# A change to a kernel

A Trainium2 kernel in raw Bass. Each change is traced through the code before it is run; then its result is given, and at the end why.

## The inputs

From the reference program:

~~~python
kernel_name = 'mk_flamingo_gated_d1_seqx_r4_5b9086'
~~~

The reference program's inputs, by name, type and shape:

~~~text
x: float32 [4, 512, 256]
ctx_1024: float32 [4, 512, 256]
g_xattn: float32 [1]
g_ffn: float32 [1]
L0_xattn_Wq: float32 [256, 256]
L0_xattn_bq: float32 [256]
L0_xattn_Wk: float32 [256, 256]
L0_xattn_bk: float32 [256]
L0_xattn_Wv: float32 [256, 256]
L0_xattn_bv: float32 [256]
L0_xattn_Wo: float32 [256, 256]
L0_xattn_bo: float32 [256]
L0_ffn_q_node_w: float32 [15, 256]
L0_ffn_q_node_b: float32 [15]
L0_ffn_q_w1: float32 [16, 256, 64]
L0_ffn_q_b1: float32 [16, 64]
L0_ffn_q_w2: float32 [16, 64, 256]
L0_ffn_q_b2: float32 [16, 256]
L0_ffn_k_node_w: float32 [15, 256]
L0_ffn_k_node_b: float32 [15]
L0_ffn_k_w1: float32 [16, 256, 64]
L0_ffn_k_b1: float32 [16, 64]
L0_ffn_k_w2: float32 [16, 64, 256]
L0_ffn_k_b2: float32 [16, 256]
L0_ffn_v_node_w: float32 [15, 256]
L0_ffn_v_node_b: float32 [15]
L0_ffn_v_w1: float32 [16, 256, 64]
L0_ffn_v_b1: float32 [16, 64]
L0_ffn_v_w2: float32 [16, 64, 256]
L0_ffn_v_b2: float32 [16, 256]
~~~

## The kernel

This version passes the check below. Parts that the changes do not touch are left out, as marked.

~~~python
import concourse.bass as bass
from concourse import mybir
from contextlib import ExitStack
F32 = mybir.dt.float32
BF16 = mybir.dt.bfloat16
I32 = mybir.dt.int32
ALU = mybir.AluOpType
ACT = mybir.ActivationFunctionType
AX = mybir.AxisListType
P = 128
B, S, D = 4, 512, 256
H, HD = 16, 16
TB = S // P
T = B * TB
KT = D // P
HG = 4
NG = H // HG
STRIP = 32
VW = HD + 1
VROW = H * VW + STRIP - VW
LEAVES, HID, DEPTH = 16, 64, 4
NODES = LEAVES - 1
SETS = 3
SLOTS = T + LEAVES - 1
NT = SETS * SLOTS
PAIRS = (SLOTS + 1) // 2
NP = SETS * PAIRS
EARLY = T - TB
GXSR = 3
ZERO_ROWS = SLOTS * P // 32
GXR = 4
YSR = 4
PR_RING = 4
PT_LAG, OUT_LAG = 3, 4
FIRST_Y = [42, 46]
Y_LAG = 3
EPS = 1e-5
MASKED = -1e30
LOWEST = -3.0e38
Q_PARTS = [0, 0, 0, 1, 1, 2]
K_PARTS = [0, 1, 2, 0, 1, 0]
ROWS = HD * len(Q_PARTS)
ROWS_MAX = ROWS + 3
WIDTH = [S - P * j for j in range(TB)]
START = [sum(WIDTH[:j]) for j in range(TB)]
SEEN = sum(WIDTH)
MAX_UNITS = [(0, [0, 1, 2, 3]), (1, [0, 1]), (1, [2, 3])] + [(i, [h]) for i in (2, 3) for h in range(HG)]
EXP_UNITS = [(j, [h]) for j in (0, 1) for h in range(HG)] + [(2, [0, 1]), (2, [2, 3]), (3, [0, 1, 2, 3])]
NU = len(MAX_UNITS)
assert NU == len(EXP_UNITS)
MAX_BANKS, EXP_BANKS = 2, 3
PV_LAG = 3
LOAD_LEAD = 3
WARM = {0: 10, 1: 6}
LEAD = 20
LN_STEPS = 14
ROUTE_STEPS = 9
NORM_AT = 16
CT_AT, XT_AT, Q_AT, K_AT = 17, 19, 22, 24
V_AT, AOT_AT, O_AT = 7, 11, 13
LN_AT, X2T_AT, NODE_AT = [None, 27, 16, 16], [None, None, 30, 28], [None, None, 34, 31]
RANK_AT = 37
X2T_LATE, NODE_LATE = 0, 2
X2T_STEP = 5
LN_PER_UNIT = 2
MINUS_AT = [13 - LEAD + 11 * n for n in range(1, 5)]
def build(nc, x, ctxt, g_x, g_f, wq, bq, wk, bk, wv, bv, wo, bo, trees, out):
# ... lines 68 to 70 left out
    parts_dram = nc.dram_tensor("parts_dram", (B, 2, 3, D, S), BF16, kind="Internal").ap()
    xs_dram = [nc.dram_tensor(f"xs_dram{s}", (SLOTS * P, D), F32, kind="Internal").ap() for s in range(SETS)]
    ys_dram = [nc.dram_tensor(f"ys_dram{s}", (SLOTS * P, D), F32, kind="Internal").ap() for s in range(SETS)]
    stack = ExitStack()
    with stack:
        def sb(name, shape, dt=F32):
            return stack.enter_context(nc.sbuf_tensor(name, shape, dt))
        def pb(name, shape, dt=F32):
            return stack.enter_context(nc.psum_tensor(name, shape, dt))
        def sem(name):
            return stack.enter_context(nc.semaphore(name))
        X = sb("X", [P, T, D])
        XS = sb("XS", [P, T, D])
        XT = sb("XT", [P, KT, S])
        CT = sb("CT", [P, KT, S])
        WQT = sb("WQT", [P, KT, D])
        WKT = sb("WKT", [P, KT, D])
        WVT = sb("WVT", [P, KT, D])
        WOT = sb("WOT", [P, KT, D])
        NODET = sb("NODET", [P, KT, SETS * NODES])
        B1T = sb("B1T", [2 * HID, SETS * LEAVES])
        Q32 = sb("Q32", [P, 4, S])
        PARTS = sb("PARTS", [P, 4, 3, S], BF16)
        QK = sb("QK", [P, 2, 2, H * S], BF16)
        VA = sb("VA", [P, 2, TB, VROW])
        PT = sb("PT", [P, 2, HG, SEEN])
        AT = sb("AT", [P, NG, S])
        OT = sb("OT", [P, 2, S])
# ... lines 99 to 122 left out
        MX = sb("MX", [P, 2, NG, TB, HG])
        MR = sb("MR", [P, 2, TB, HG])
        MP = sb("MP", [P, 2, TB, 3, HG], BF16)
        MT = sb("MT", [3 * HG, 2, S], BF16)
        SC = sb("SC", [P, T, SETS * NODES])
        POSI = sb("POSI", [P, T * SETS], I32)
        LEAFI = MX[:, :, :, :, :].rearrange("p n g t h -> p (n g t h)").bitcast(I32)[:, 0:NT]
        CX = [XS[:, TB * (B - 1):TB * B, :]] * (B - 1) + [Q32[:, 0:2, :].rearrange("p c (t d) -> p (c t) d", d=D)]
        pt0 = PT[:, 0, :, :].rearrange("p h s -> p (h s)")
        pt1 = PT[:, 1, :, :].rearrange("p h s -> p (h s)")
        RAW = [pt0[:, KT * D * n:KT * D * (n + 1)].rearrange("p (a d) -> p a d", a=KT) for n in range(4)]
        RAWN = pt1[0:SETS * NODES, 0:D]
        RAWB1 = pt1[0:SETS * LEAVES, D:D + 2 * HID]
        AOT = AT[:, 0:KT, :]
        AO = AT[:, KT:2 * KT, :].rearrange("p c (t d) -> p (c t) d", d=D)
        W1 = QK[:, 0, :, :].rearrange("p a n -> p (a n)").bitcast(F32)[:, 0:SETS * LEAVES * 2 * HID]
        W2 = [QK[:, 1, 0, :].bitcast(F32), QK[:, 1, 1, :].bitcast(F32), pt0[:, 0:LEAVES * D]]
        used = [0]
        def carve(region, cols, dt=F32):
            words = cols * (2 if dt == BF16 else 4) // 4
            used[0] += words
            part = region[:, used[0] - words:used[0]]
            return part if dt == F32 else part.bitcast(dt)
        vaf = VA[:, :, :, :].rearrange("p a t c -> p (a t c)")
        atf = AT[:, :, :].rearrange("p g s -> p (g s)")
        def va(n, t):
            return VA[:, n, t, 0:H * VW].rearrange("p (h c) -> p h c", c=VW)
        TS = T * SETS
        q32f = Q32[:, :, :].rearrange("p c s -> p (c s)")
        GO = carve(q32f, TS * NODES, BF16).rearrange("p (n k) -> p n k", k=NODES)
        LV = [carve(q32f, TS * 2 ** d, BF16).rearrange("p (n k) -> p n k", k=2 ** d) for d in (1, 2, 3, 4)]
        CUM = carve(q32f, TS * LEAVES, BF16)
        RKA = carve(q32f, EARLY * SETS * LEAVES)
        assert used[0] <= q32f.shape[1]
        used[0] = 0
        RKB = carve(atf, TB * SETS * LEAVES)
        OVER = carve(atf, TB * SETS * LEAVES)
        LEQ = carve(atf, SETS * SLOTS * 2 * LEAVES, BF16)
        LEAFF = carve(atf, SETS * SLOTS)
        assert used[0] <= atf.shape[1] and SLOTS % 2
        used[0] = 0
        GX = Q32[:, :, :].rearrange("p c s -> p (c s)").rearrange("p (n k d) -> p n k d", n=GXR, k=2)
        GXS = carve(pt1, GXSR * 2 * D).rearrange("p (n k a c) -> p n k a c", n=GXSR, k=2, a=2)
        W1S = carve(pt1, 2 * 2 * 2 * HID).rearrange("p (n k d) -> p n k d", n=2, k=2)
        HT = carve(pt1, 2 * 2 * P).rearrange("p (n k d) -> p n k d", n=2, k=2)
# ... lines 168 to 171 left out
        COUNT = carve(partsf, SETS * LEAVES, I32)
        PAGES = carve(partsf, SETS * LEAVES)
        MORE = carve(partsf, SETS * LEAVES)
        FIRST = carve(partsf, SETS * LEAVES)
        ROOM = carve(partsf, SETS * LEAVES)
        BACK = carve(partsf, SETS * LEAVES)
        STEP = carve(partsf, SETS * LEAVES)
        ENDS = carve(partsf, SETS * 2 * LEAVES)
        POSF = carve(partsf, TS)
        YS = carve(partsf, YSR * 2 * D).rearrange("p (n k d) -> p n k d", n=YSR, k=2)
        assert used[0] <= partsf.shape[1]
        YQ = [region[:, 0:T // 2 * D].rearrange("p (t d) -> p t d", d=D) for region in (vaf, atf)]
        YV = QK[:, 1, 0, :].bitcast(F32).rearrange("p (t d) -> p t d", t=T)
        def y_rows(s, t):
            return (YQ[t // (T // 2)][:, t % (T // 2), :], XS[:, t, :], YV[:, t, :])[s]
        YT = QK[:, 1, 1, :].bitcast(F32).rearrange("p (n s k c) -> p n s k c", n=2, s=2, k=KT)
        PR = Q32[:, :, :]
        PRT = QK[:, 0, 0, 0:4 * S].bitcast(F32).rearrange("p (n s) -> p n s", n=2)
# ... lines 190 to 198 left out
        def ps_y(i):
            return ps_a if i % 2 == 0 else ps_d
        def ps_xt(u):
            return ps_pv[:, :] if u % 2 == 0 else ps_exp[:, 2, :]
        def ps_prt(n):
            return ps_pv[:, :] if n % 2 == 0 else ps_exp[:, 2, :]
# ... lines 205 to 216 left out
        a_full, a_free = sem("a_full"), sem("a_free")
        d_full, d_free = sem("d_full"), sem("d_free")
# ... lines 219 to 229 left out
        exp_full, exp_free = sem("exp_full"), sem("exp_free")
# ... lines 231 to 233 left out
        xs_out = [sem(f"xs_out{s}") for s in range(SETS)]
# ... lines 235 to 237 left out
        w2_in = [sem(f"w2_in{n}") for n in range(SETS)]
        sel_ready, rank_full, pos_ready, leaf_ready = (
            sem(n) for n in ("sel_ready", "rank_full", "pos_ready", "leaf_ready"))
# ... lines 241 to 248 left out
        def front(b, names):
            return [(bank, (name, b, m)) for name in names for m, bank in enumerate("dd" if name == "v" else "ad")]
        def back(b):
            return [("a", ("aot", b, 0)), ("d", ("aot", b, 1)), ("a", ("o", b, 0)), ("d", ("o", b, 1))]
        def scores(b):
            return [("a", ("x2t", b, 0)), ("d", ("x2t", b, 1)), ("d", ("n", b, 0))]
# ... lines 255 to 279 left out
        turn = {}
# ... lines 281 to 287 left out
        def parts_done(b, c=3):
            return 2 * b + c // 2 + 1
        def claim(pe, what):
            if turn[what]:
                pe.wait_ge(emptied[bank_of[what]], turn[what])
            return scratch[bank_of[what]]
        def slots(p):
            first = SLOTS * (p // PAIRS) + 2 * (p % PAIRS)
            return [first] if p % PAIRS == PAIRS - 1 else [first, first + 1]
        def rows(p):
            first = 2 * P * (p % PAIRS)
            return slice(first, first + P * len(slots(p)))
        block = stack.enter_context(nc.Block())
        @block.sync
        def _(sp):
# ... lines 303 to 315 left out
            def bounce_out(b):
                for c in range(4):
                    sp.wait_ge(parts_dve if c % 2 else parts_ready, parts_done(b, c))
                    sp.dma_start(parts_dram[b, c // 2, :, P * (c % 2):P * (c % 2 + 1), :].rearrange("n p s -> p n s"),
                                 PARTS[:, c, :, :]).then_inc(parts_out[c // 2] if b else first_out[c % 2], 16)
            def first_bounce_in():
                for m in range(2):
                    sp.wait_ge(first_out[m], 32)
                    for s, used in enumerate((Q_PARTS, K_PARTS)):
                        for g, n in enumerate(used):
                            sp.dma_start(QK[g:ROWS:len(used), 0, s, H // 2 * S * m:H // 2 * S * (m + 1)].rearrange(
                                "p (h s) -> p h s", h=H // 2),
                                parts_dram[0, s, n, P * m:P * (m + 1), :].rearrange("(h p) s -> p h s", p=HD)
                                ).then_inc(first_in[m], 16)
            def bounce_in(b):
                if b >= 2:
                    sp.wait_ge(exp_full, NU * NG * (b - 1))
                for s, used in enumerate((Q_PARTS, K_PARTS)):
                    sp.wait_ge(parts_out[s], 32 * b)
                    for g, n in enumerate(used):
                        sp.dma_start(QK[g:ROWS:len(used), b % 2, s, :].rearrange("p (h s) -> p h s", h=H),
                                     parts_dram[b, s, n].rearrange("(h p) s -> p h s", p=HD)).then_inc(qk_in[b % 2], 16)
            def load_ctx(b):
                sp.wait_ge(a_full, turn["ct", b - 1, 0] + 1)
                sp.wait_ge(d_full, turn["ct", b - 1, 1] + 1)
                if b == B - 1:
                    sp.wait_ge(parts_ready, parts_done(b - 1))
                    sp.wait_ge(parts_dve, parts_done(b - 1))
                sp.dma_start(CX[b], cr[b]).then_inc(c_in[b], 16)
            def fill_rows(s):
                if s == 0:
                    sp.wait_ge(zero_ready, 1)
                each = ZERO_ROWS * D // P
                flat = xs_dram[s].rearrange("r d -> (r d)").rearrange("(p n e) -> p n e", p=P, e=each)
                n = SLOTS * P // ZERO_ROWS // 4
                for k in range(4):
                    sp.wait_ge(exp_full, NU * NG * s + 6 * k + 2)
                    sp.dma_start(flat[:, n * k:n * (k + 1), :],
                                 zeros[:, :].unsqueeze(1).to_broadcast([P, n, each])).then_inc(xs_zero[s], 16)
# ... lines 355 to 359 left out
            bounce_in(1)
            fill_rows(0)
            for b in range(B):
                if b + 2 < B:
                    bounce_out(b + 2)
                if b + 3 < B:
                    load_ctx(b + 3)
                if b + 2 < B:
                    bounce_in(b + 2)
                    fill_rows(b + 1)
                if b == B - 2:
                    sp.wait_ge(exp_full, NU * NG * (B - 1))
                    for s in range(SETS):
                        sp.dma_start(W1[:, LEAVES * 2 * HID * s:LEAVES * 2 * HID * (s + 1)].rearrange("p (l n) -> p l n", l=LEAVES),
                                     trees[s][2].rearrange("l (p j) h -> p l (j h)", j=2)).then_inc(w1_in, 16)
            for s in range(SETS):
                if s == 0:
                    sp.wait_ge(exp_full, NU * NG * B)
                if s == 2:
                    sp.wait_ge(pv_done, TB * NG * B)
                sp.dma_start(W2[s][0:HID, :].rearrange("p (l d) -> p l d", l=LEAVES),
                             trees[s][4].rearrange("l h d -> h l d")).then_inc(w2_in[s], 16)
                sp.dma_start(W2[s][HID + 1:P, :].rearrange("p (l d) -> p l d", l=LEAVES),
                             trees[s][4][:, 1:HID, :].rearrange("l h d -> h l d")).then_inc(w2_in[s], 16)
                sp.dma_start(W2[s][HID:HID + 1, :], trees[s][5].rearrange("(a l) d -> a (l d)", a=1)).then_inc(w2_in[s], 16)
            def load_rows(u):
                k = len(slots(u))
                if u == 0:
                    sp.wait_ge(pos_ready, 3)
                if u % PAIRS == 0:
                    sp.wait_ge(xs_out[u // PAIRS], 16 * T)
                if u >= GXR:
                    sp.wait_ge(xt_full, u - GXR + 1)
                sp.dma_start(GX[:, u % GXR, 0:k, :],
                             xs_dram[u // PAIRS][rows(u), :].rearrange("(k p) d -> p k d", p=P)
                             ).then_inc(gx_in[u % GXR], 16)
            for u in range(LOAD_LEAD):
                load_rows(u)
            for i in range(NP + GXR + 1):
                if i + LOAD_LEAD < NP:
                    load_rows(i + LOAD_LEAD)
                r = i - GXR - 1
                if r >= 0:
                    n = len(slots(r))
                    sp.wait_ge(y_free, r + 1)
                    sp.dma_start(ys_dram[r // PAIRS][rows(r), :].rearrange("(k p) d -> p k d", p=P),
                                 YS[:, r % YSR, 0:n, :]).then_inc(y_out[r % YSR], 16)
            for n in range(T):
                sp.wait_ge(out_ready, n + 1)
                sp.dma_start(outr[n // TB, :, n % TB, :], X[:, n, :]).then_inc(out_done, 16)
            sp.wait_ge(out_done, 16 * T)
        @block.gpsimd
        def _(pool):
            links = 0
            def link(ins):
                nonlocal links
                links += 1
                ins.then_inc(chain_pool, 1)
                pool.wait_ge(chain_pool, links)
            made = 0
            def const(ins):
                nonlocal made
                made += 1
                ins.then_inc(consts, 1)
                pool.wait_ge(consts, made)
            link(nc.gpsimd.memset(ident[:, :], 0.0))
            link(nc.gpsimd.affine_select(out=ident[:, :], in_=ident[:, :], compare_op=ALU.not_equal, fill=1.0,
# ... lines 427 to 444 left out
            def small(dst, src):
                pool.dma_start(dst, src).then_inc(small_in, 16)
            small(gates[:, 0:1], g_x.to_broadcast([P, 1]))
            small(gates[:, 1:2], g_f.to_broadcast([P, 1]))
            small(bvb[:, :], bv.rearrange("(a d) -> a d", a=1).to_broadcast([P, D]))
            for s in range(SETS):
                small(nbb[:, NODES * s:NODES * (s + 1)],
                      trees[s][1].rearrange("(a d) -> a d", a=1).to_broadcast([P, NODES]))
                pool.dma_start(RAWN[NODES * s:NODES * (s + 1), :], trees[s][0]).then_inc(node_in, 16)
                for k in range(2):
                    pool.dma_start(RAWB1[LEAVES * s:LEAVES * (s + 1), HID * k:HID * (k + 1)],
                                   trees[s][3]).then_inc(node_in, 16)
            small(bob[:, :], bo.rearrange("(a d) -> a d", a=1).to_broadcast([P, D]))
            def split(b):
                for c in (0, 2):
                    bank, what = ("a", "d")[c % 2], (("q", "k")[c // 2], b, c % 2)
                    pool.wait_ge(emptied[bank], turn[what] + 1)
                    link(nc.gpsimd.tensor_tensor(Q32[:, c, :], Q32[:, c, :], PARTS[:, c, 0, :], ALU.subtract))
                    link(nc.gpsimd.tensor_copy(PARTS[:, c, 1, :], Q32[:, c, :]))
                    nc.gpsimd.tensor_tensor(PARTS[:, c, 2, :], Q32[:, c, :], PARTS[:, c, 1, :],
                                            ALU.subtract).then_inc(parts_ready, 1)
                    pool.wait_ge(parts_ready, parts_done(b, c))
            split(0)
            split(1)
            nc.gpsimd.memset(zeros[:, :], 0.0).then_inc(zero_ready, 1)
            pool.wait_ge(small_in, 16 * SMALLS)
            pool.wait_ge(tanh_done, 1)
            nc.gpsimd.tensor_scalar(bob[:, :], bob[:, :], tg[:, 0:1], None, ALU.mult).then_inc(bob_ready, 1)
            pool.wait_ge(bob_ready, 1)
            for b in range(B):
                pool.wait_ge(xn_ready, XN1_TURN(b))
                xb = X[:, TB * b:TB * (b + 1), :]
                nc.gpsimd.tensor_tensor(xb, xb, bob[:, :].unsqueeze(1).to_broadcast([P, TB, D]), ALU.add).then_inc(xb_ready, 1)
                if b + 2 < B:
                    split(b + 2)
            def scatter(s, t):
                c = t * SETS + s
                if t == 0:
                    pool.wait_ge(xs_zero[s], 64)
                nc.gpsimd.indirect_dma_start(
                    out=xs_dram[s][:, :], out_offset=bass.IndirectOffsetOnAxis(ap=POSI[:, c:c + 1], axis=0),
                    in_=XS[:, t, :], in_offset=None).then_inc(xs_out[s], 16)
            pool.wait_ge(xn_ready, XN2_TURN(B - 2))
            pool.wait_ge(pos_ready, 1)
            for t in range(EARLY):
                scatter(0, t)
            pool.wait_ge(xn_ready, XN2_TURN(B - 1))
            pool.wait_ge(pos_ready, 2)
            for t in range(EARLY, T):
                scatter(0, t)
            pool.wait_ge(pos_ready, 3)
            for s in range(1, SETS):
                for t in range(T):
                    ahead = t // 2 - 2 if s == 1 else 10 + 3 * t // 4
                    if ahead > 0:
                        pool.wait_ge(h_full, ahead)
                    scatter(s, t)
            def stored(s):
                for n in range(YSR):
                    pool.wait_ge(y_out[n], 16 * len(range(n, PAIRS * (s + 1), YSR)))
            def gather_y(s, t):
                c = t * SETS + s
                nc.gpsimd.indirect_dma_start(
                    out=y_rows(s, t), out_offset=None, in_=ys_dram[s][:, :],
                    in_offset=bass.IndirectOffsetOnAxis(ap=POSI[:, c:c + 1], axis=0)).then_inc(u_in[s][t // TB], 16)
            pool.wait_ge(leaf_ready, 1)
            for s in range(2):
                stored(s)
                for t in range(T if s == 0 else 2 * TB):
                    pool.wait_ge(y_full, PAIRS * (s + 1) + 4 + t)
                    gather_y(s, t)
            stored(2)
            later = [(2, 0), (1, 2), (2, 1), (1, 3), (2, 2), (2, 3)]
            for m, (s, t) in enumerate((s, TB * b + t) for s, b in later for t in range(TB)):
                pool.wait_ge(s_full, 1 + m // 2)
                gather_y(s, t)
        @block.scalar
        def _(act):
# ... lines 523 to 525 left out
            def evac(what, dst, src, func=ACT.Copy, **kw):
                act.wait_ge(a_full, turn[what] + 1)
                nc.scalar.activation(dst, src, func, **kw).then_inc(a_free, 1)
            def evac_d(what, dst, src):
                act.wait_ge(d_full, turn[what] + 1)
                nc.scalar.activation(dst, src, ACT.Copy).then_inc(d_free, 1)
            wide = [ps[:, :].rearrange("p (a s) -> p a s", a=KT) for ps in (ps_a, ps_d)]
            def evac_parts(what, c, s):
                act.wait_ge(a_full, turn[what] + 1)
                nc.scalar.activation(Q32[:, c, :], ps_a[:, :], ACT.Identity, bias=bias[:, s, 0:1])
                nc.scalar.activation(PARTS[:, c, 0, :], ps_a[:, :], ACT.Identity, bias=bias[:, s, 0:1]
                                     ).then_inc(a_free, 1)
            def evac_xt(b):
                if b:
                    act.wait_ge(d_full, turn["k", b - 1, 1] + 1)
                evac(("xt", b, 0), XT[:, 0, :], ps_a[:, :])
            def evac_ct(b):
                if b:
                    act.wait_ge(d_full, turn["v", b - 1, 1] + 1)
                evac(("ct", b, 0), CT[:, 0, :], ps_a[:, :])
            def evac_q(b):
                if b == 0:
                    act.wait_ge(bias_done, 1)
                else:
                    act.wait_ge(parts_ready, parts_done(b - 1))
                    for n in range(2):
                        act.wait_ge(parts_out[n] if b > 1 else first_out[n], 32 * max(1, b - 1))
                evac_parts(("q", b, 0), 0, 0)
            def evac_k(b):
                evac_parts(("k", b, 0), 2, 1)
            def evac_minus_max(grp):
                if grp >= 2:
                    act.wait_ge(mt_in[grp % 2], 48 * (grp // 2))
                evac(("m", grp), MT[:, grp % 2, :], ps_a[0:3 * HG, 0:S // 2].bitcast(BF16))
            def load_minus_max(grp):
                b, hg = divmod(grp, NG)
                act.wait_ge(a_free, turn["m", grp] + 1)
                for n in range(3):
                    act.dma_start(QK[ROWS + n:ROWS + n + 1, b % 2, 0, HG * S * hg:HG * S * (hg + 1)].rearrange(
                        "p (h s) -> p h s", h=HG), MT[HG * n:HG * (n + 1), grp % 2, :]).then_inc(mt_in[grp % 2], 16)
            def evac_pv(b, hg):
                grp = NG * b + hg
                act.wait_ge(pv_done, TB * (grp + 1))
                if grp >= 2:
                    act.wait_ge(d_full, turn["t", (grp - 2) // NG, (grp - 2) % NG] + 1)
                nc.scalar.activation(OT[:, grp % 2, :], ps_pv[:, :], ACT.Copy).then_inc(ot_ready, 1)
            def evac_aot(b):
                if b:
                    act.wait_ge(d_full, turn["o", b - 1, 1] + 1)
                evac(("aot", b, 0), AOT[:, 0, :], ps_a[:, :])
# ... lines 576 to 592 left out
            for b in range(B):
                for hg in range(NG):
# ... lines 595 to 597 left out
                    for u, (j, heads) in enumerate(EXP_UNITS):
                        k = NU * grp + u
                        act.wait_ge(exp_full, k + 1)
                        w = WIDTH[j]
                        nc.scalar.activation(
# ... lines 603 to 630 left out
            evac(("x2t", B - 1, 0), XT[:, 0, :], ps_a[:, :])
            act.wait_ge(leaf_ready, 1)
            def evac_y(n):
                act.wait_ge(ta_full, n + 1)
                nc.scalar.activation(YT[:, n // 2 % 2, n % 2, 0, :], ps_exp[:, 0, :], ACT.Copy).then_inc(ta_free, 1)
# ... lines 636 to 673 left out
        def _(pe):
            pe.wait_ge(consts, 2)
            def transposes(what, srcs, idn=ident, dt=F32):
                ps = claim(pe, what)
                ps = ps[:, :] if dt == F32 else ps[:, :].bitcast(dt)
                at = 0
                for src in srcs:
                    k, m = src.shape[0], src.shape[1]
                    last = nc.tensor.transpose(ps[0:m, at:at + k], src, idn[0:k, 0:k])
                    at += k
                last.then_inc(filled[bank_of[what]], 1)
            def turn_w(n):
                pe.wait_ge(w_in[n], 16)
                transposes(("w", n), [RAW[n][:, a, P * k:P * (k + 1)] for k in range(KT) for a in range(KT)])
            def turn_x(b, halves=range(KT)):
                pe.wait_ge(xn_ready, XN1_TURN(b))
                for k in halves:
                    transposes(("xt", b, k), [XS[:, TB * b + t, P * k:P * (k + 1)] for t in range(TB)])
            def turn_ctx(b, halves=range(KT)):
                pe.wait_ge(c_in[b], 16)
                for k in halves:
                    transposes(("ct", b, k), [CX[b][:, t, P * k:P * (k + 1)] for t in range(TB)])
            def project(b, nm, wt, src, what, halves):
                for m in halves:
                    ps = claim(pe, (nm, b, m))
                    if m == 0:
                        pe.wait_ge(a_free, turn[what, b, 0] + 1)
                        pe.wait_ge(d_free, turn[what, b, 1] + 1)
                    for k in range(KT):
                        last = nc.tensor.matmul(ps[:, :], wt[:, k, P * m:P * (m + 1)], src[:, k, :],
                                                start=(k == 0), stop=(k == KT - 1))
                    last.then_inc(filled[bank_of[nm, b, m]], 1)
            def project_q(b, halves=range(KT)):
                project(b, "q", WQT, XT, "xt", halves)
            def project_k(b, halves=range(KT)):
                project(b, "k", WKT, CT, "ct", halves)
            def project_v(b, halves=range(2)):
                for u in halves:
                    ps = claim(pe, ("v", b, u))
                    for t in range(2):
                        for k in range(KT):
                            last = nc.tensor.matmul(ps[:, D * t:D * (t + 1)],
                                                    CT[:, k, P * (2 * u + t):P * (2 * u + t + 1)], WVT[:, k, :],
                                                    start=(k == 0), stop=(k == KT - 1))
                    last.then_inc(d_full, 1)
            def q_of(b, h, rows, lo, hi):
                return QK[0:rows, b % 2, 0, S * h + lo:S * h + hi]
            def k_of(b, h, rows, lo, hi):
                return QK[0:rows, b % 2, 1, S * h + lo:S * h + hi]
# ... lines 723 to 743 left out
            def exp_unit(b, n):
# ... lines 745 to 760 left out
                nc.tensor.matmul(ps[:, :, 0:P], identb[:, :], maskt[:, :].unsqueeze(1).to_broadcast([P, len(heads), P]),
                                 start=False, stop=True, skip_group_check=True).then_inc(exp_full, 1)
            def pv(b, hg, j):
                grp = NG * b + hg
                if hg == 0 and j == 0:
                    pe.wait_ge(d_free, turn["v", b, 1] + 1)
                if j == 0 and grp:
                    pe.wait_ge(ot_ready, grp)
# ... lines 769 to 776 left out
            def minus_max(grp):
                pe.wait_ge(mp_ready, grp + 1)
                transposes(("m", grp), [MP[:, grp % 2, t, :, :].rearrange("p n h -> p (n h)") for t in range(TB)], identb,
                           BF16)
            def by_token(b, hg):
                pe.wait_ge(ot_ready, NG * b + hg + 1)
                transposes(("t", b, hg), [OT[:, (NG * b + hg) % 2, P * j:P * (j + 1)] for j in range(TB)])
            def turn_ao(b):
                pe.wait_ge(d_free, turn["t", b, NG - 1] + 1)
                for k in range(KT):
                    transposes(("aot", b, k), [AO[:, t, P * k:P * (k + 1)] for t in range(TB)])
            def project_o(b, halves=range(2)):
                for u in halves:
                    ps = claim(pe, ("o", b, u))
                    if u == 0:
                        pe.wait_ge(a_free, turn["aot", b, 0] + 1)
                        pe.wait_ge(d_free, turn["aot", b, 1] + 1)
                    for t in range(2):
                        for k in range(KT):
                            last = nc.tensor.matmul(ps[:, D * t:D * (t + 1)],
                                                    AOT[:, k, P * (2 * u + t):P * (2 * u + t + 1)], WOT[:, k, :],
                                                    start=(k == 0), stop=(k == KT - 1))
                    last.then_inc(filled[bank_of["o", b, u]], 1)
            def hold(n):
                for _ in range(n):
                    nc.tensor.matmul(ps_max[:, 0, :], identb[:, :], onesb[:, :].unsqueeze(1).to_broadcast([P, TB, P]),
                                     start=True, stop=True)
            def second_norm_pe(b):
                if b == B - 1:
                    pe.wait_ge(a_free, turn["o", b, 0] + 1)
                    pe.wait_ge(d_free, turn["o", b, 1] + 1)
                else:
                    pe.wait_ge(xn_ready, XN2_TURN(b))
                rows_of = X if b == B - 1 else XS
                for k in range(KT):
                    transposes(("x2t", b, k), [rows_of[:, TB * b + t, P * k:P * (k + 1)] for t in range(TB)])
            def node_scores_pe(b):
                ps = claim(pe, ("n", b, 0))
                pe.wait_ge(a_free, turn["x2t", b, 0] + 1)
                pe.wait_ge(d_free, turn["x2t", b, 1] + 1)
                w = SETS * NODES
                for t in range(TB):
# ... lines 819 to 828 left out
            def ranks(ps, first, last):
                nc.tensor.matmul(ps, trib[:, :], sel[:, w * first:w * last], start=True, stop=False,
                                 skip_group_check=True)
                lo = 0 if first else 1
                nc.tensor.matmul(ps[:, w * lo:w * (last - first)], onesb[:, :],
                                 CUM[:, w * (first + lo - 1):w * (last - 1)], start=False, stop=True,
                                 skip_group_check=True)
            def early_ranks():
                pe.wait_ge(sel_ready, 1)
                pe.wait_ge(max_free, NU * NG * B)
                ranks(ps_max[:, 0, 0:T // 2 * w], 0, T // 2)
                ranks(ps_max[:, 1, 0:(EARLY - T // 2) * w], T // 2, EARLY)
                nc.tensor.matmul(ps_max[:, 1, (EARLY - T // 2) * w:(EARLY - T // 2 + 1) * w], onesb[:, :],
                                 CUM[:, w * (EARLY - 1):w * EARLY], start=True, stop=True,
                                 skip_group_check=True).then_inc(rank_full, 1)
# ... lines 844 to 849 left out
            turn_w(2)
            pe.wait_ge(a_free, turn["w", 2] + 1)
            project_v(0)
            turn_w(3)
# ... lines 854 to 914 left out
            by_token(B - 1, NG - 1)
            pe.wait_ge(pos_ready, 1)
            hold(2)
            turn_ao(B - 1)
            hold(3)
            project_o(B - 1)
            hold(4)
            second_norm_pe(B - 1)
            hold(3)
            node_scores_pe(B - 1)
            pe.wait_ge(exp_free, NU * NG * B)
            pe.wait_ge(sel_ready, 2)
            ranks(ps_exp[:, 0, 0:TB * w], EARLY, T)
            nc.tensor.matmul(ps_exp[:, 1, 0:w], onesb[:, :], CUM[:, w * (T - 1):w * T], start=True,
                             stop=True).then_inc(rank_full, 1)
            pe.wait_ge(w1_in, 48)
            pe.wait_ge(leaf_ready, 1)
            def turn_y(n):
                b, s = divmod(n, 2)
                pe.wait_ge(u_in[s][b], 16 * TB)
                for k in range(KT):
                    if n:
                        pe.wait_ge((ta_free, td_free)[k], n)
                    for t in range(TB):
                        last = nc.tensor.transpose(ps_exp[:, k, P * t:P * (t + 1)],
                                                   y_rows(s, TB * b + t)[:, P * k:P * (k + 1)], ident[:, :])
                    last.then_inc((ta_full, td_full)[k], 1)
            leaf = {}
            for i in range(NP + 2):
                if i < NP:
                    pe.wait_ge(gx_in[i % GXR], 16 * (i // GXR + 1))
                    if i >= 2:
# ... lines 947 to 972 left out
                if 0 <= r < NP:
                    for s in range(SETS):
                        if SLOTS * s in slots(r):
                            pe.wait_ge(w2_in[s], 48)
                    pe.wait_ge(ht_free, r + 1)
                    if r >= 2:
# ... lines 979 to 1020 left out
        def _(dve):
            links = 0
            def link(ins):
                nonlocal links
                links += 1
                ins.then_inc(chain_dve, 1)
                dve.wait_ge(chain_dve, links)
# ... lines 1028 to 1051 left out
            def normed(n):
                return nc.vector.tensor_scalar(XS[:, n, :], X[:, n, :], mv[:, n, 0:1], y0[:, n:n + 1],
                                               ALU.subtract, ALU.mult)
            def second_norm(b, step):
                if step < LN_STEPS:
                    row_stats(TB * b, TB * (b + 1), step)
                elif step < LN_STEPS + TB:
                    ins = normed(TB * b + step - LN_STEPS)
                    if step == LN_STEPS + TB - 1:
                        ins.then_inc(xn_ready, 1)
            def norm_in(b):
                if b == B - 1:
                    dve.wait_ge(a_full, turn["ct", b - 1, 0] + 1)
                    dve.wait_ge(d_full, turn["ct", b - 1, 1] + 1)
                for t in range(TB):
                    last = normed(TB * b + t)
                last.then_inc(xn_ready, 1)
            def evac(what, fn):
                dve.wait_ge(d_full, turn[what] + 1)
                fn().then_inc(d_free, 1)
            def copy(dst, src):
                return lambda: nc.vector.tensor_copy(dst, src)
            wide = ps_d[:, :].rearrange("p (a s) -> p a s", a=KT)
            def evac_parts(what, c, s):
                dve.wait_ge(d_full, turn[what] + 1)
                link(nc.vector.tensor_scalar(PARTS[:, c, 0, :], ps_d[:, :], bias[:, s, 1:2], None, ALU.add))
                nc.vector.scalar_tensor_tensor(out=Q32[:, c, :], in0=ps_d[:, :], scalar=bias[:, s, 1:2],
                                               in1=PARTS[:, c, 0, :], op0=ALU.add, op1=ALU.subtract).then_inc(d_free, 1)
            def split(what, c):
                dve.wait_ge(d_free, turn[what] + 1)
                link(nc.vector.tensor_copy(PARTS[:, c, 1, :], Q32[:, c, :]))
                nc.vector.tensor_tensor(PARTS[:, c, 2, :], Q32[:, c, :], PARTS[:, c, 1, :],
                                        ALU.subtract).then_inc(parts_dve, 1)
            def evac_xt(b):
                evac(("xt", b, 1), copy(XT[:, 1, :], ps_d[:, :]))
            def evac_ct(b):
                evac(("ct", b, 1), copy(CT[:, 1, :], ps_d[:, :]))
            def evac_q(b):
                if b:
                    dve.wait_ge(parts_ready, parts_done(b - 1))
                    for n in range(2):
                        dve.wait_ge(parts_out[n] if b > 1 else first_out[n], 32 * max(1, b - 1))
                evac_parts(("q", b, 1), 1, 0)
            def evac_k(b):
                evac_parts(("k", b, 1), 3, 1)
            def evac_v(b, halves=range(2)):
                if b >= 2:
                    dve.wait_ge(pv_done, TB * NG * (b - 1))
                for u in halves:
                    dve.wait_ge(d_full, turn["v", b, u] + 1)
                    for t in range(2):
                        last = nc.vector.tensor_tensor(va(b % 2, 2 * u + t)[:, :, 0:HD],
                                                       ps_d[:, D * t:D * (t + 1)].rearrange("p (h c) -> p h c", h=H),
                                                       bvb[:, :].rearrange("p (h c) -> p h c", h=H), ALU.add)
                    last.then_inc(d_free, 1)
            def take_max(b, n):
                hg, (i, heads) = n // NU, MAX_UNITS[n % NU]
# ... lines 1109 to 1121 left out
            def split_max(grp):
                b, hg = divmod(grp, NG)
                dve.wait_ge(max_free, NU * (grp + 1))
                if grp >= 2:
                    dve.wait_ge(a_full, turn["m", grp - 2] + 1)
                m = [MP[:, grp % 2, :, n, :] for n in range(3)]
                link(nc.vector.tensor_scalar(MR[:, 0], MX[:, b % 2, hg], -1.0, None, ALU.mult))
                link(nc.vector.tensor_copy(m[0], MR[:, 0]))
                link(nc.vector.tensor_tensor(MR[:, 1], MR[:, 0], m[0], ALU.subtract))
                link(nc.vector.tensor_copy(m[1], MR[:, 1]))
                nc.vector.tensor_tensor(m[2], MR[:, 1], m[1], ALU.subtract).then_inc(mp_ready, 1)
            def maxima(k):
                if 0 <= k < NU * NG * B:
                    take_max(k // (NU * NG), k % (NU * NG))
                    if k % NU == NU - 1:
                        split_max(k // NU)
            def normalise(b, hg):
                if hg == 0 and b:
                    dve.wait_ge(a_full, turn["aot", b - 1, 0] + 1)
                    dve.wait_ge(d_full, turn["aot", b - 1, 1] + 1)
                dve.wait_ge(d_full, turn["t", b, hg] + 1)
                o = ps_d[:, :].rearrange("p (n c) -> p n c", c=STRIP)
                link(nc.vector.reciprocal(rden[:, :], o[:, :, HD]))
                nc.vector.tensor_tensor(
                    AO[:, :, HG * HD * hg:HG * HD * (hg + 1)].rearrange("p t (h c) -> p t h c", c=HD),
                    o[:, :, 0:HD].rearrange("p (t h) c -> p t h c", h=HG),
                    rden[:, :].rearrange("p (t h) -> p t h", h=HG).unsqueeze(3).to_broadcast([P, TB, HG, HD]),
                    ALU.mult).then_inc(d_free, 1)
            def evac_aot(b):
                evac(("aot", b, 1), copy(AOT[:, 1, :], ps_d[:, :]))
# ... lines 1152 to 1169 left out
            def evac_scores(b):
                w = SETS * NODES
                dve.wait_ge(d_full, turn["n", b, 0] + 1)
                if b == B - 2:
                    nc.vector.tensor_copy(node_sum[:, :], ps_d[:, w * TB:w * (TB + 1)])
                for t in range(TB):
                    n = TB * b + t
                    if b == B - 1:
                        last = nc.vector.scalar_tensor_tensor(
                            out=SC[:, n, :], in0=ps_d[:, w * t:w * (t + 1)], scalar=y0[:, n:n + 1], in1=SC[:, n, :],
                            op0=ALU.mult, op1=ALU.add)
                    else:
                        last = nc.vector.tensor_tensor(SC[:, n, :], ps_d[:, w * t:w * (t + 1)], nbb[:, :], ALU.add)
                last.then_inc(d_free, 1)
            def score_shift(b):
                lo, hi = TB * b, TB * (b + 1)
                link(nc.vector.scalar_tensor_tensor(out=shift[:, :], in0=mv[:, lo:hi, 0], scalar=-1.0, in1=y0[:, lo:hi],
                                                    op0=ALU.mult, op1=ALU.mult))
                for t in range(TB):
                    last = nc.vector.scalar_tensor_tensor(out=SC[:, lo + t, :], in0=node_sum[:, :], scalar=shift[:, t:t + 1],
                                                          in1=nbb[:, :], op0=ALU.mult, op1=ALU.add)
                link(last)
# ... lines 1192 to 1234 left out
            def route(first, last, step):
                lo, hi = SETS * first, SETS * last
                if step == 0:
                    dve.wait_ge(d_free, turn["n", last // TB - 1, 0] + 1)
                    if first == 0:
                        dve.wait_ge(parts_ready, parts_done(B - 1))
                    link(nc.vector.tensor_scalar(GO[:, lo:hi, :].rearrange("p n k -> p (n k)"),
                                                 SC[:, first:last, :].rearrange("p t n -> p (t n)"), 0.0, None, ALU.is_ge))
                elif step == 1:
                    link(nc.vector.tensor_copy(LV[0][:, lo:hi, 1], GO[:, lo:hi, 0]))
                elif step == 2:
                    link(nc.vector.tensor_scalar(LV[0][:, lo:hi, 0], GO[:, lo:hi, 0], -1.0, 1.0, ALU.mult, ALU.add))
                elif step < ROUTE_STEPS:
                    d, c = (step - 1) // 2, step % 2
                    child = LV[d][:, lo:hi, :].rearrange("p n (k c) -> p n k c", c=2)
                    if c:
                        link(nc.vector.tensor_tensor(child[:, :, :, 1], LV[d - 1][:, lo:hi, :],
                                                     GO[:, lo:hi, 2 ** d - 1:2 ** (d + 1) - 1], ALU.mult))
                    else:
                        link(nc.vector.tensor_tensor(child[:, :, :, 0], LV[d - 1][:, lo:hi, :], child[:, :, :, 1],
                                                     ALU.subtract))
                elif step < ROUTE_STEPS + last - first:
                    t = first + step - ROUTE_STEPS
                    if t == 0:
                        ins = nc.vector.tensor_copy(CUM[:, 0:w], sel[:, 0:w])
                    else:
                        ins = nc.vector.tensor_tensor(CUM[:, w * t:w * (t + 1)], CUM[:, w * (t - 1):w * t],
                                                      sel[:, w * t:w * (t + 1)], ALU.add)
                    if t == last - 1:
                        ins.then_inc(sel_ready, 1)
                        if last < T:
                            dve.wait_ge(sel_ready, 1)
                    else:
                        link(ins)
            sel4 = LV[3].rearrange("p (t s) k -> p t s k", s=SETS)
            posf, posi = (v.rearrange("p (t s) -> p t s", s=SETS) for v in (POSF, POSI[:, :]))
            ends = ENDS.rearrange("p (s n k) -> p s n k", s=SETS, n=2)
            def of_leaf(v, lo, hi, tiles):
                return v.rearrange("p (s k) -> p s k", s=SETS)[:, lo:hi, :].unsqueeze(1).to_broadcast(
                    [P, tiles, hi - lo, LEAVES])
            def by_tile(v, tiles):
                return v.rearrange("p (t s k) -> p t s k", t=tiles, s=SETS)
            def count_pages(total):
                link(nc.vector.tensor_scalar(COUNT, total, float(P - 1), None, ALU.add))
                link(nc.vector.tensor_scalar(COUNT, COUNT, 7, None, ALU.arith_shift_right))
            def store_places(rank4, first, last, lo, hi):
                at = slice(first, last)
                link(nc.vector.tensor_tensor(rank4, rank4, sel4[:, at, lo:hi, :], ALU.mult))
                link(nc.vector.tensor_reduce(posf[:, at, lo:hi], rank4, AX.X, ALU.add))
                nc.vector.tensor_copy(posi[:, at, lo:hi], posf[:, at, lo:hi]).then_inc(pos_ready, 1)
            def early_places():
                w, half = SETS * LEAVES, T // 2
                nc.vector.memset(ONE16, 1.0)
                dve.wait_ge(rank_full, 1)
                count_pages(ps_max[:, 1, (EARLY - half) * w:(EARLY - half + 1) * w])
                link(nc.vector.tensor_copy(PAGES, COUNT))
                for s in range(SETS):
                    last = nc.vector.tensor_tensor_scan(ends[:, s, 0, :], ONE16, PAGES[:, LEAVES * s:LEAVES * (s + 1)],
                                                        0.0, ALU.mult, ALU.add)
                link(last)
                link(nc.vector.tensor_tensor(FIRST.rearrange("p (s k) -> p s k", s=SETS), ends[:, :, 0, :],
                                             PAGES.rearrange("p (s k) -> p s k", s=SETS), ALU.subtract))
                rank4 = by_tile(RKA, EARLY)
                for lo, hi, ps in ((0, half, ps_max[:, 0, 0:half * w]), (half, EARLY, ps_max[:, 1, 0:(EARLY - half) * w])):
                    last = nc.vector.scalar_tensor_tensor(
                        out=rank4[:, lo:hi], in0=of_leaf(FIRST, 0, SETS, hi - lo), scalar=float(P), op0=ALU.mult,
                        op1=ALU.add, in1=by_tile(ps, hi - lo))
                link(last)
                store_places(rank4, 0, EARLY, 0, SETS)
                link(nc.vector.tensor_scalar(ROOM, PAGES, float(P), None, ALU.mult))
                for s in range(SETS):
                    last = nc.vector.tensor_scalar(BACK[:, LEAVES * s:LEAVES * (s + 1)],
                                                   FIRST[:, LEAVES * s:LEAVES * (s + 1)],
                                                   ends[:, s, 0, LEAVES - 1:LEAVES], None, ALU.subtract)
                link(last)
# ... lines 1310 to 1333 left out
            def leaf_list():
# ... lines 1335 to 1347 left out
                link(nc.vector.scalar_tensor_tensor(out=LEAFF, in0=each[:, :, LEAVES - 1], scalar=-float(LEAVES),
                                                    in1=LEAFF, op0=ALU.mult, op1=ALU.add))
                nc.vector.tensor_scalar(LEAFI, LEAFF, float(LEAVES - 1), None, ALU.min).then_inc(leaf_ready, 1)
            for b in range(B):
                for k in range(NU * NG + (PV_LAG if b == B - 1 else 0)):
# ... lines 1353 to 1380 left out
                        if k == K_AT + 2:
                            evac_k(b + 2)
                        if k == K_AT + 3:
                            split(("k", b + 2, 1), 3)
                    if b and k >= LN_AT[b]:
                        for step in range(LN_PER_UNIT):
                            second_norm(b - 1, LN_PER_UNIT * (k - LN_AT[b]) + step)
                    if b == 2 and k == X2T_LATE + 1:
                        evac(("x2t", 0, 1), copy(XT[:, 1, :], ps_d[:, :]))
                    if b == 2 and k == NODE_LATE + 1:
                        evac_scores(0)
                    if b >= 2 and k == X2T_AT[b] + 2:
                        evac(("x2t", b - 1, 1), copy(XT[:, 1, :], ps_d[:, :]))
                    if b >= 2 and k == NODE_AT[b] + 2:
                        evac_scores(b - 1)
                    if b == B - 1 and k == NODE_AT[b] + 3:
                        for step in range(ROUTE_STEPS + EARLY):
                            route(0, EARLY, step)
                    if b == B - 1 and k == RANK_AT + 1:
                        early_places()
            normalise(B - 1, NG - 1)
            evac_aot(B - 1)
            evac_back(B - 1)
            for step in range(1, X2T_STEP):
                second_norm(B - 1, step)
            evac(("x2t", B - 1, 1), copy(XT[:, 1, :], ps_d[:, :]))
            for step in range(X2T_STEP, LN_STEPS):
                second_norm(B - 1, step)
            score_shift(B - 1)
            evac_scores(B - 1)
            for step in range(ROUTE_STEPS + TB):
                route(T - TB, T, step)
            for step in range(LN_STEPS, LN_STEPS + TB):
                second_norm(B - 1, step)
            def fin_row(r):
                dve.wait_ge(o_full, r + 1)
                nc.vector.scalar_tensor_tensor(out=X[:, r, :], in0=ps_y(r)[:, 0:D], scalar=rd[:, r, 1:2],
                                               in1=X[:, r, :], op0=ALU.mult, op1=ALU.add).then_inc(out_ready, 1)
            late_places()
            leaf_list()
            dve.wait_ge(leaf_ready, 1)
            dve.wait_ge(w1_in, 48)
            def leaves_of(i):
                return [nc.vector.value_load(LEAFI[0:1, j:j + 1], min_val=0, max_val=LEAVES - 1)
                        for j in slots(i)]
            def evac_y(n):
                dve.wait_ge(td_full, n + 1)
                nc.vector.tensor_copy(YT[:, n // 2 % 2, n % 2, 1, :], ps_exp[:, 1, :]).then_inc(td_free, 1)
# ... lines 1429 to 1466 left out
SMALLS = 4 + 3
def XN1_TURN(b):
    return [1, 2, 3, 4][b]
def XN2_TURN(b):
    return [5, 6, 7, 8][b]
_INS = (["x", "ctx_1024", "g_xattn", "g_ffn"]
        + [f"L0_xattn_{n}" for n in ("Wq", "bq", "Wk", "bk", "Wv", "bv", "Wo", "bo")]
        + [f"L0_ffn_{t}_{n}" for t in "qkv" for n in ("node_w", "node_b", "w1", "b1", "w2", "b2")])
def kernel(**inputs):
# ... lines 1476 to 1481 left out
    for name in _INS:
        a = _np.ascontiguousarray(inputs[name])
        arrays[f"in_{name}_dram"] = a
        args.append(nc.dram_tensor(f"in_{name}_dram", a.shape, _mybir.dt.from_np(a.dtype), kind="ExternalInput").ap())
    out = nc.dram_tensor("out_dram", (B, S, D), _mybir.dt.float32, kind="ExternalOutput").ap()
    trees = [args[12 + 6 * s:18 + 6 * s] for s in range(SETS)]
# ... lines 1488 to 1491 left out
~~~

## The check

Each version is built for the chip and then run in the instruction-level simulator with its race detector on. The run must end, and the outputs must be finite and agree with the reference within bounds. A version can fail by a data race, a semaphore race, a deadlock, NaN or inf, wrong values, a read of memory that it has not written, or a refusal by the build. The simulator fills memory that was never written with NaN and refuses most reads of bytes that still belong to an earlier tile.

## Change 1, to the kernel above

~~~diff
--- before.py
+++ after.py
@@ -372,6 +372,9 @@
                     for s in range(SETS):
                         sp.dma_start(W1[:, LEAVES * 2 * HID * s:LEAVES * 2 * HID * (s + 1)].rearrange("p (l n) -> p l n", l=LEAVES),
                                      trees[s][2].rearrange("l (p j) h -> p l (j h)", j=2)).then_inc(w1_in, 16)
+            def other_rows(s):
+                sp.dma_start(W2[s][HID + 1:P, :].rearrange("p (l d) -> p l d", l=LEAVES),
+                             trees[s][4][:, 1:HID, :].rearrange("l h d -> h l d")).then_inc(w2_in[s], 16)
             for s in range(SETS):
                 if s == 0:
                     sp.wait_ge(exp_full, NU * NG * B)
@@ -379,8 +382,8 @@
                     sp.wait_ge(pv_done, TB * NG * B)
                 sp.dma_start(W2[s][0:HID, :].rearrange("p (l d) -> p l d", l=LEAVES),
                              trees[s][4].rearrange("l h d -> h l d")).then_inc(w2_in[s], 16)
-                sp.dma_start(W2[s][HID + 1:P, :].rearrange("p (l d) -> p l d", l=LEAVES),
-                             trees[s][4][:, 1:HID, :].rearrange("l h d -> h l d")).then_inc(w2_in[s], 16)
+                if s < 2:
+                    other_rows(s)
                 sp.dma_start(W2[s][HID:HID + 1, :], trees[s][5].rearrange("(a l) d -> a (l d)", a=1)).then_inc(w2_in[s], 16)
             def load_rows(u):
                 k = len(slots(u))
@@ -398,6 +401,8 @@
             for i in range(NP + GXR + 1):
                 if i + LOAD_LEAD < NP:
                     load_rows(i + LOAD_LEAD)
+                if i == PAIRS:
+                    other_rows(2)
                 r = i - GXR - 1
                 if r >= 0:
                     n = len(slots(r))
@@ -486,7 +491,13 @@
                     in_=XS[:, t, :], in_offset=None).then_inc(xs_out[s], 16)
             pool.wait_ge(xn_ready, XN2_TURN(B - 2))
             pool.wait_ge(pos_ready, 1)
+            paced = {2: (exp_full, NU * NG * B), 4: (d_free, turn["t", B - 1, NG - 1] + 1),
+                     5: (a_free, turn["aot", B - 1, 0] + 1), 6: (a_free, turn["o", B - 1, 0] + 1),
+                     7: (d_free, turn["o", B - 1, 1] + 1), 8: (d_free, turn["x2t", B - 1, 1] + 1),
+                     10: (d_free, turn["n", B - 1, 0] + 1)}
             for t in range(EARLY):
+                if t in paced:
+                    pool.wait_ge(*paced[t])
                 scatter(0, t)
             pool.wait_ge(xn_ready, XN2_TURN(B - 1))
             pool.wait_ge(pos_ready, 2)
@@ -927,8 +938,15 @@
             ranks(ps_exp[:, 0, 0:TB * w], EARLY, T)
             nc.tensor.matmul(ps_exp[:, 1, 0:w], onesb[:, :], CUM[:, w * (T - 1):w * T], start=True,
                              stop=True).then_inc(rank_full, 1)
+            pe.wait_ge(pos_ready, 2)
+            hold(10)
+            pe.wait_ge(pos_ready, 3)
+            hold(8)
+            pe.wait_ge(leaf_ready, 1)
+            hold(8)
+            pe.wait_ge(xs_out[0], 16 * T)
+            hold(6)
             pe.wait_ge(w1_in, 48)
-            pe.wait_ge(leaf_ready, 1)
             def turn_y(n):
                 b, s = divmod(n, 2)
                 pe.wait_ge(u_in[s][b], 16 * TB)
@@ -1260,7 +1278,7 @@
                     else:
                         ins = nc.vector.tensor_tensor(CUM[:, w * t:w * (t + 1)], CUM[:, w * (t - 1):w * t],
                                                       sel[:, w * t:w * (t + 1)], ALU.add)
-                    if t == last - 1:
+                    if t == last - 1 and last > T // 2:
                         ins.then_inc(sel_ready, 1)
                         if last < T:
                             dve.wait_ge(sel_ready, 1)
@@ -1393,9 +1411,11 @@
                         evac(("x2t", b - 1, 1), copy(XT[:, 1, :], ps_d[:, :]))
                     if b >= 2 and k == NODE_AT[b] + 2:
                         evac_scores(b - 1)
+                    if b == B - 1 and 6 <= k < 6 + ROUTE_STEPS + T // 2:
+                        route(0, T // 2, k - 6)
                     if b == B - 1 and k == NODE_AT[b] + 3:
-                        for step in range(ROUTE_STEPS + EARLY):
-                            route(0, EARLY, step)
+                        for step in range(ROUTE_STEPS + EARLY - T // 2):
+                            route(T // 2, EARLY, step)
                     if b == B - 1 and k == RANK_AT + 1:
                         early_places()
             normalise(B - 1, NG - 1)
~~~

### Trace

1. The diff, hunk by hunk.
- SP: `other_rows(s)` now holds the DMA into `W2[s][HID + 1:P]` on `w2_in[s]`.
- SP set loop: that DMA is issued in place only for s < 2.
- SP row loop: `other_rows(2)` is issued at `i == PAIRS`, after `load_rows(i + LOAD_LEAD)`.
- Pool: `paced` adds waits on `exp_full`, `d_free` and `a_free` before early `scatter(0, t)` for t = 2, 4, 5, 6, 7, 8, 10.
- PE: after the second `rank_full` come waits on `pos_ready` 2 and 3, `leaf_ready` 1 and `xs_out[0]` 256, with holds of 10, 8, 8 and 6 matmuls into `ps_max[:, 0, :]`. The `leaf_ready` wait moves ahead of `w1_in`.
- DVE `route`: `sel_ready` is raised only if `last > T // 2`.
- DVE loop: `route(0, 8, k - 6)` runs in batch 3 for k = 6..22, and `route(8, 12, ...)` at k = 34.

2. Constants: T = 16, TB = 4, EARLY = 12, SLOTS = 31, PAIRS = 16, NP = 48, NU = 11, so each batch has 44 units. ROUTE_STEPS = 9 and w = 48.

3. W2 count. Can `pe.wait_ge(w2_in[s], 48)` still be met for s = 2? Rows 0:64 and row 64 are issued in the set loop, giving 32, and `other_rows(2)` brings 48. Only the full total is waited on in the printed lines, so no partial count is ambiguous.

4. W2 deadlock. PE needs set 2 where `SLOTS * s in slots(r)` holds 62. `slots(31)` is [61] and `slots(32)` is [62, 63], so the wait is at r = 32. SP reaches i = 16 after `y_free` 11 (i = 15, r = 10) and `load_rows(19)`, which waits `xt_full` 16. `load_rows(16)`, at i = 13, waits `xs_out[1]`, whose scatters wait for at most `h_full` 5. None of these needs W2[2], so there is no cycle.

5. W2 bytes. W2[2] is `pt0[:, 0:4096]`. SP has already passed `pv_done, TB * NG * B` in program order, so the last PT readers are finished when the later DMA is issued. `GXS`, `W1S` and `HT` are carved from `pt1`, not `pt0`. PE reads this part of W2 only behind the count of 48.

6. Pool keys. Do all the keys exist in `turn`, on the bank each wait assumes? `back` gives aot 0 on a, o 0 on a and o 1 on d. `scores` gives x2t 1 on d and n on d. `normalise` raises `d_free` for t. Existing PE waits use the same expressions for t, aot, o and x2t, and DVE's `route` for n. Both ACT and DVE raise `d_free`, but a new use of the bank is filled only after `claim` waits for the previous release, so the increments are serial and a value names one release.

7. Pool deadlock. Can the last paced wait, `d_free` for ("n", 3, 0), depend on Pool itself? Pool's `xb_ready` increments and splits precede it. In the printed lines `evac_scores(3)` follows `evac_back(3)`, x2t and `score_shift`; none waits on a scatter there. `xs_out[0]` is awaited in the printed code at 256, which already needed the late scatters behind `xn_ready` 8 and `pos_ready` 2, both later than n. `evac_back` and `row_stats` are left out, so their inner waits are not established.

8. Scatter sources. Delayed scatters read `XS[:, t]` for t < 12 and POSI set 0 columns. The last LayerNorm writes XS 12..15. Set 1 gathers into XS come after `stored(1)` in Pool order, behind full store counts that need set 1 rows, whose first load waits for its 16 scatters. Set 0's scatters are complete too, since `load_rows(0)` waits `xs_out[0]` 256. `late_places` is left out; the printed order never made it wait for these scatters, so slowing them removes no edge.

9. PE waits. `rank_full` 2 is raised before the new waits. DVE's late places then raise `pos_ready` 2 and 3 and `leaf_list` raises `leaf_ready`; the old PE already waited for `leaf_ready` at this point with nothing issued between. `xs_out[0]` 256 depends on Pool, whose paced conditions are all met by earlier PE work: the n(3) scores precede these waits, and its `pos_ready` 2 comes from DVE. SP's `xs_zero[0]` fill belongs to an earlier phase. No loop.

10. Hold bank. Each hold writes 4 x 128 fp32 = 2 KiB, exactly bank `ps_max[:, 0]`. Its known reader is `early_places`, ended by `pos_ready` 1, which PE waited for before the earlier holds. Could DVE be reading `ps_max` in late places? The body is left out, but the retained holds in `hold(2)` through `hold(3)` already overwrite bank 0 before late ranks exist. Late ranks are in `ps_exp` banks 0 and 1, which the holds do not touch. FFN writes come later on PE, where the Trainium skill's TensorE page states that matmuls complete in program order. Operands `identb` and `onesb` are the ones used by the retained holds.

11. Route trips. Step 0 at k = 6 waits for `turn["n", 1, 0] + 1`. `evac_scores(0)` ran in batch 2 at k = 3 and `evac_scores(1)` at k = 36, so SC 0..7 exist. Steps 9..16 give t = 0..7: t = 0 copies, t = 7 takes `link` since 8 > 8 is false. At k = 34, 13 steps give route steps 0..12, t = 8..11; the t = 8 add reads the linked CUM 7. Its score wait is n(2), evacuated at k = 33. At t = 11 `sel_ready` becomes 1 and DVE waits for it. `route(12, 16)` makes it 2. PE's waits of 1 and 2 still match, and all earlier selections have completed through links.

12. Earlier Q32 use. GO, LV and CUM share Q32 and are now written up to 28 units sooner. Is Q32 still live? Step 0 waits `parts_ready` 8, Pool's last split of batch 3, which follows ACT's evacuations and therefore the PE reads of `CX[3]`. DVE's own batch 3 split of columns 1 and 3 was issued in batch 1 at K_AT + 3 = 27; many linked DVE operations of batch 2 lie between, on a strict FIFO engine. PARTS, not Q32, feeds the bounce DMA. Nothing printed writes Q32 again before GX.

13. Interleaving. From k = 16 `second_norm(2)` alternates with route steps. Every route step here is linked, and its outputs are only in Q32. `row_stats` is left out, but it ran in batches where Q32 held live Q and K values, and `normed` uses mv, y0 and XS. The shapes are the old ones over fewer tiles, so the operands remain legal.

14. Weighing. No fault was reached. The riskiest new access is the early routing write into Q32, closed by `dve.wait_ge(parts_ready, parts_done(B - 1))` together with DVE order. Next is the hold traffic beside late places, kept to `ps_max` bank 0. The `sel_ready` count and the `w2_in[2]` total both come out right. The forecast is that the version passes, with the residual risk in the left-out bodies.

Verdict before the run: it passes the check (chance of passing: 90 in 100).

### Result

The version passed the check. It also gave the right result on a Trainium2 chip.

## Why change 1 passed

A near version failed with a semaphore race:

~~~text
SemaphoreRace: PE (I-5459) waits for semaphore $149 xs_out0 >= 208, which can be met by Pool (I-574) (incremented it to 16), Pool (I-577) (incremented it to 32), Pool (I-581) (incremented it to 48), Pool (I-584) (incremented it to 64), Pool (I-588) (incremented it to 80), Pool (I-592) (incremented it to 96), Pool (I-596) (incremented it to 112), Pool (I-600) (incremented it to 128), Pool (I-604) (incremented it to 144), Pool (I-607) (incremented it to 160), Pool (I-611) (incremented it to 176), Pool (I-614) (incremented it to 192), Pool (I-619) (incremented it to 208) and also by Pool (I-584) (incremented it to 64), Pool (I-588) (incremented it to 80), Pool (I-592) (incremented it to 96), Po [cut]
~~~

From that version to this one:

~~~diff
--- before.py
+++ after.py
@@ -940,9 +940,10 @@
                              stop=True).then_inc(rank_full, 1)
             pe.wait_ge(pos_ready, 2)
+            hold(10)
+            pe.wait_ge(pos_ready, 3)
             hold(8)
-            for t in range(EARLY, T):
-                pe.wait_ge(xs_out[0], 16 * (t + 1))
-                hold(5)
             pe.wait_ge(leaf_ready, 1)
+            hold(8)
+            pe.wait_ge(xs_out[0], 16 * T)
             hold(6)
             pe.wait_ge(w1_in, 48)
~~~

The change could most easily have broken at PE's new wait on the set 0 scatters. The 16 calls `scatter(0, t)` each do `.then_inc(xs_out[s], 16)` on one semaphore, and Pool waits for none to finish before issuing the next. The passing version has PE wait once, `pe.wait_ge(xs_out[0], 16 * T)`, that is 256. No smaller subset of the 16 scatters reaches 256, so the wait means all of them.

The near version looped over `range(EARLY, T)` with `pe.wait_ge(xs_out[0], 16 * (t + 1))`, starting at 16 * 13 = 208. Its run reports PE waiting for `xs_out0 >= 208`, "which can be met by" one list of Pool increments "and also by" another. Thirteen of sixteen scatters make 208, and nothing fixes which thirteen. Only that loop touched partial counts; the rest of the differing lines change the holds, add a `pos_ready` 3 wait and add the single wait for 256.

The deciding rule is in the message, and the Trainium skill's DMA page supports it: a DMA's engines finish independently, so with several DMAs in flight on one semaphore an intermediate value does not tell whose data landed. In the near version only `hold(5)` followed each partial wait and the last wait was 256, so wrong data is not implied by the printed lines.

The trace in hindsight. The forecast was right. No single step decided it. Step 9 checked the `xs_out[0]` 256 wait only for deadlock; the test for ambiguous counts was made in step 3 for `w2_in` and in step 6 for the bank releases, not for `xs_out[0]`.

Step 12 is false twice. "split of columns 1 and 3 was issued in batch 1 at K_AT + 3 = 27": the printed line there splits column 3 only, and column 1's call is left out. "Nothing printed writes Q32 again before GX": `early_places` writes `RKA`, and the later `route` calls write `GO`, `LV` and `CUM`, all carved from `q32f`.

Steps 7, 8, 9, 10 and 13 leaned on left-out `evac_back`, `row_stats` or `late_places`; the pass settles those doubts for the simulator, and the chip run gave the right result.

To carry over. When a wait is added on a semaphore that several DMAs in flight increment, check that its threshold counts every increment that is ordered neither after the wait nor after the increments that the wait counts. A threshold that leaves such an increment out does not name which DMAs have landed.
